# A change to a kernel

A Trainium2 kernel in raw Bass. Each change is traced through the code before it is run; then its result is given, and at the end why.

## The inputs

From the reference program:

~~~python
kernel_name = 'mk_gps_d2_gnn_r8_40cd40'
~~~

The reference program's inputs, by name, type and shape:

~~~text
x: float32 [1250, 512]
src: int32 [40000]
dst: int32 [40000]
edge_attr_8: float32 [40000, 8]
L0_gnn_Wq: float32 [512, 512]
L0_gnn_bq: float32 [512]
L0_gnn_Wk: float32 [512, 512]
L0_gnn_bk: float32 [512]
L0_gnn_Wv: float32 [512, 512]
L0_gnn_bv: float32 [512]
L0_gnn_Wo: float32 [512, 512]
L0_gnn_bo: float32 [512]
L0_gnn_ln_att_g: float32 [512]
L0_gnn_ln_att_b: float32 [512]
L0_gnn_ln_ff_g: float32 [512]
L0_gnn_ln_ff_b: float32 [512]
L0_gnn_W1: float32 [1024, 512]
L0_gnn_b1: float32 [1024]
L0_gnn_W2: float32 [512, 1024]
L0_gnn_b2: float32 [512]
L0_mix_Wq: float32 [512, 8, 64]
L0_mix_bq: float32 [8, 64]
L0_mix_Wk: float32 [512, 8, 64]
L0_mix_bk: float32 [8, 64]
L0_mix_Wv: float32 [512, 8, 64]
L0_mix_bv: float32 [8, 64]
L0_mix_Wo: float32 [8, 64, 512]
L0_mix_bo: float32 [512]
L0_mix_ln1_scale: float32 [512]
L0_mix_ln1_bias: float32 [512]
L0_mix_W1: float32 [512, 256]
L0_mix_b1: float32 [256]
L0_mix_W2: float32 [256, 512]
L0_mix_b2: float32 [512]
L0_mix_ln2_scale: float32 [512]
L0_mix_ln2_bias: float32 [512]
L0_ffn_ln_g: float32 [512]
L0_ffn_ln_b: float32 [512]
L0_ffn_Wq: float32 [512, 512]
L0_ffn_Wk: float32 [512, 512]
L0_ffn_Wv: float32 [512, 512]
L0_ffn_Wo: float32 [512, 512]
L0_ffn_qn_g: float32 [64]
L0_ffn_kn_g: float32 [64]
L0_ffn_gate_W: float32 [512, 8]
L0_ffn_gate_b: float32 [8]
L0_ffn_W1: float32 [8, 512, 256]
L0_ffn_b1: float32 [8, 256]
L0_ffn_W2: float32 [8, 256, 512]
L0_ffn_b2: float32 [8, 512]
L1_gnn_W_gcn: float32 [512, 512]
L1_gnn_b_gcn: float32 [512]
L1_gnn_W_dense: float32 [512, 512]
L1_gnn_b_dense: float32 [512]
L1_mix_w_qkv: float32 [1536, 512]
L1_mix_w_proj: float32 [512, 512]
L1_mix_b_proj: float32 [512]
L1_mix_w_q: float32 [8, 64]
L1_mix_w_k: float32 [8, 64]
L1_ffn_w_q: float32 [512, 512]
L1_ffn_keys: float32 [8, 256, 2, 32]
L1_ffn_weight_down_embed: float32 [8192, 512]
L1_ffn_weight_up_embed: float32 [8192, 512]
~~~

## The kernel

This version passes the check below. Parts that the changes do not touch are left out, as marked.

~~~python
from contextlib import ExitStack
import concourse.bass as bass
from concourse import mybir
ALU = mybir.AluOpType
ACT = mybir.ActivationFunctionType
AX_X = mybir.AxisListType.X
F32 = mybir.dt.float32
I32 = mybir.dt.int32
U32 = mybir.dt.uint32
BF16 = mybir.dt.bfloat16
F16 = mybir.dt.float16
KEY_HIGH = 2048.0
NODES = 1250
TP = 125
TILES = NODES // TP
C = 512
KC = C // 128
HEADS = 8
DH = C // HEADS
PAIRS = HEADS // 2
EDGES = 40000
EP = 128
EC = 320
USED = -(-EDGES // EP)
# ... lines 25 to 30 left out
ROW = HEADS + 1
CELLS = NODES * NODES
TABLE_ROWS = 1564032
# ... lines 34 to 46 left out
SLOT = 5120
def gps_two_layers(nc, d):
    ctx = ExitStack()
    with ctx:
        def sem(name):
            return ctx.enter_context(nc.semaphore(name))
        TOP = 53200
        arena = ctx.enter_context(nc.sbuf_tensor("arena", [128, TOP], F32))
        banks = ctx.enter_context(nc.psum_tensor("banks", [128, 8 * BANK], F32))
# ... lines 56 to 58 left out
            def take(self, n):
                self.at += n
                assert self.at <= self.end, (self.at, self.end)
                return arena[:, self.at - n:self.at]
        def bank(b, n=1):
            return banks[:, b * BANK:(b + n) * BANK]
# ... lines 65 to 70 left out
        def tok(t, n=1):
            return slice(t * TP, (t + n) * TP)
        X = rows(arena[:, 0:SLOT])
        XN = rows(arena[:, SLOT:2 * SLOT])
        slot = [arena[:, (2 + i) * SLOT:(3 + i) * SLOT] for i in range(4)]
        BIG = 6 * SLOT
        SMALL = 42480
        const = Space(SMALL, TOP)
        ident = const.take(128)
# ... lines 80 to 89 left out
        s_dve = sem("dve_step")
# ... lines 91 to 101 left out
        def link(dve, ins):
            steps["dve"] += 1
            ins.then_inc(s_dve, 1)
            dve.wait_ge(s_dve, steps["dve"])
# ... lines 106 to 109 left out
        def leave_stage(eng, name):
            steps[name] += 1
            eng.drain().then_inc(s_stage, 1)
            eng.wait_ge(s_stage, 3 * steps[name])
        def pass_stage(eng, name):
            steps[name] += 1
            eng.drain().then_inc(s_stage, 1)
# ... lines 117 to 146 left out
        def transpose_tile(dst, src):
            for k in range(KC):
                last = nc.tensor.transpose(dst[:, k, :], src[:, k * 128:(k + 1) * 128], ident[0:TP, 0:TP])
# ... lines 150 to 154 left out
        def unused_products(dst, moving, n):
            for _ in range(n):
                nc.tensor.matmul(dst, ident[0:moving.shape[0], :], moving, start=True, stop=True)
        def load(eng, dst, name, s):
# ... lines 159 to 161 left out
            eng.dma_start(dst, src).then_inc(s, 16)
        EVEN = 112
        def spread(eng, dst, src, s):
            eng.dma_start(dst[0:EVEN], src[0:EVEN]).then_inc(s, 16)
            eng.dma_start(dst[EVEN:TP], src[EVEN:TP]).then_inc(s, 16)
        ZERO_LINE, ZERO_LINES = 576, 8
        zeros = arena[:, BIG:BIG + ZERO_LINE]
        s_table0 = sem("first_of_table_zeroed")
        s_table1 = sem("rest_of_table_zeroed")
        TC = 2 * UP
        TURNS = EC // TC
        KEYS_AT = TOP - 4 * UP * EP
        LINES = 2 * TURNS
# ... lines 175 to 179 left out
        edge = Space(36864, SMALL)
        vals = edge.take(EC * ROW)
        key = edge.take(EC)
        cell = edge.take(EC)
        away = edge.take(EC)
        later = edge.take(2 * EP)
        spill = edge.take(2 * GE)
        repeats = edge.take(TC)
        in_prev, in_next, key2 = (edge.take(UP) for _ in range(3))
        in_even = [edge.take(EP // 2).bitcast(BF16) for _ in range(UP)]
# ... lines 190 to 201 stand in the diff
        parts3 = marks.take((EC + 1) * ROW * 3 // 2 + 1).bitcast(BF16)
        by_part = parts3[:, 3 * ROW:3 * ROW + EC * ROW * 3].rearrange("p (n w) -> p n w", w=3)
        top_keys = Space(KEYS_AT, TOP)
        keyrow = [[top_keys.take(UP * EP) for _ in range(2)] for _ in range(2)]
# ... lines 206 to 212 left out
        s_part = sem("weight_parts_ready")
        s_wide = sem("key_lines_spread")
        s_row = sem("key_rows_copied")
        s_same = sem("equal_keys_marked")
# ... lines 217 to 222 stand in the diff
        s_bias_in = sem("bias_rows_spread")
        s_bias_out = sem("bias_rows_copied")
        def bias_bank(i):
            return bank(BIAS_BANKS[i % 4] if i < MIX_BIASES else 2 + i - MIX_BIASES)
        def spread_bias(pe, i):
            if 4 <= i < MIX_BIASES:
                pe.wait_ge(s_bias_out, i - 3)
            for half in range(2):
                r = 2 * i + half
                last = nc.tensor.matmul(bias_bank(i)[0:TP, half * C // 2:(half + 1) * C // 2],
                                        ident[0:2 * BIASES, r:r + 1].to_broadcast([2 * BIASES, TP]), bias_rows,
                                        start=True, stop=True)
            last.then_inc(s_bias_in, 1)
        def copy_bias(act, i, row):
            act.wait_ge(s_bias_in, i + 1)
            nc.scalar.activation(row[0:TP, :], bias_bank(i)[0:TP, :], ACT.Copy).then_inc(s_bias_out, 1)
        def const_pool(pool):
            nc.gpsimd.memset(zeros, 0.0).then_inc(s_const, 1)
            nc.gpsimd.memset(ident, 0.0)
# ... lines 242 to 247 stand in the diff
            pool.wait_ge(s_const, 2)
            nc.gpsimd.affine_select(out=ident, in_=ident, compare_op=ALU.not_equal, fill=1.0, base=0,
                                    pattern=[[-1, 128]], channel_multiplier=1)
            own = later[0:EP, 0:EP]
            nc.gpsimd.affine_select(out=own, in_=own, compare_op=ALU.is_gt, fill=0.0, base=0,
                                    pattern=[[-1, EP]], channel_multiplier=1).then_inc(s_const, 1)
        def const_sp(sp):
            sp.dma_start(src_i[0:EP, :].bitcast(I32), d["src"]).then_inc(s_sd_in, 16)
            sp.dma_start(dst_i[0:EP, :].bitcast(I32), d["dst"]).then_inc(s_sd_in, 16)
            sp.dma_start(bias_rows, d["L0_bias_rows"]).then_inc(s_sd_in, 16)
            sp.dma_start(bias[0:EP, 0:EC * HEADS], d["edge_attr_8"]).then_inc(s_bias, 16)
            spread(sp, X[0:TP, :, :].rearrange("p t c -> p (t c)"), d["x"], s_x)
        ZERO = EP * ZERO_LINES * ZERO_LINE
        ZERO_PARTS = TABLE_ROWS * ROW // ZERO
        ZERO_REST = (TABLE_ROWS * ROW - ZERO_PARTS * ZERO) // EP
        REST_LINES = 9
        assert EP * ZERO_REST + ZERO_PARTS * ZERO == TABLE_ROWS * ROW and ZERO_REST % REST_LINES == 0
        ZERO_FIRST = 2
        FIRST_ROWS = ZERO_FIRST * ZERO // ROW
        ZEROED_FIRST = 16 * (ZERO_FIRST + 1)
        ZEROED_REST = 16 * (ZERO_PARTS - ZERO_FIRST) + 1
        def zero_part(sp, n, s):
            flat = d["table"].rearrange("r w -> (r w)")
            sp.dma_start(flat[n * ZERO:(n + 1) * ZERO].rearrange("(p r a) -> p r a", p=EP, r=ZERO_LINES),
                         zeros.unsqueeze(1).to_broadcast([EP, ZERO_LINES, ZERO_LINE])).then_inc(s, 16)
        def zero_table(sp):
            sp.wait_ge(s_const, 1)
            flat = d["table"].rearrange("r w -> (r w)")
            for n in range(ZERO_FIRST):
                zero_part(sp, n, s_table0)
            sp.dma_start(flat[ZERO_PARTS * ZERO:TABLE_ROWS * ROW].rearrange("(p r a) -> p r a", p=EP, r=REST_LINES),
# ... lines 279 to 284 left out
        def table_zeroed(eng):
            eng.wait_ge(s_table0, ZEROED_FIRST)
            eng.wait_ge(s_table1, ZEROED_REST)
        def key_rows_act(act):
            act.wait_ge(s_keyT, 2)
            nc.scalar.activation(keysT[:, 0:4 * EP], bank(2), ACT.Copy)
            nc.scalar.activation(keysT[:, 4 * EP:KEY_BLOCKS * EP], bank(4)[:, 0:EP], ACT.Copy).then_inc(s_keyT, 1)
            act.wait_ge(s_wide, 1)
            nc.scalar.activation(keyrow[1][1][0:EP, (UP - 1) * EP:UP * EP], bank(5)[0:EP, 0:EP],
                                 ACT.Copy).then_inc(s_row, 1)
# ... lines 295 to 297 left out
        def spread_key(dst, c):
            b, k = divmod(c % EC, BLOCK_KEYS)
# ... lines 300 to 310 left out
        def copy_row(act, h):
# ... lines 312 to 317 left out
            nc.scalar.activation(keyrow[n % 2][half][0:EP, :], line_bank(h)[0:EP, :], ACT.Copy).then_inc(s_row, 1)
        def edges_dve(dve):
            dve.wait_ge(s_sd_in, 48)
            dve.wait_ge(s_const, 3)
            nc.vector.tensor_copy(key[0:EP, :], dst_i[0:EP, :].bitcast(I32))
            nc.vector.tensor_copy(spill[0:EP, GE:2 * GE], spill[0:EP, 0:GE].bitcast(I32))
            link(dve, nc.vector.tensor_copy(src_f[0:EP, :], src_i[0:EP, :].bitcast(I32)))
            link(dve, nc.vector.scalar_tensor_tensor(out=key[0:EP, :], in0=key[0:EP, :], scalar=float(NODES),
# ... lines 326 to 331 stand in the diff
            by_block = key[0:EP, :].rearrange("p (b c) -> p b c", c=BLOCK_KEYS)
            link(dve, nc.vector.tensor_scalar(key_halves[0:EP, :, 0, :], by_block, 1.0 / KEY_HIGH, None, ALU.mult))
            nc.vector.scalar_tensor_tensor(out=key_halves[0:EP, :, 1, :], in0=key_halves[0:EP, :, 0, :], scalar=-KEY_HIGH,
                                           in1=by_block, op0=ALU.mult, op1=ALU.add).then_inc(s_keyT, 1)
            nc.vector.tensor_tensor(away[0:EP, :].rearrange("p (g c) -> p g c", c=GE),
                                    spill[0:EP, GE:2 * GE].unsqueeze(1).to_broadcast([EP, GROUPS, GE]),
                                    key[0:EP, :].rearrange("p (g c) -> p g c", c=GE), ALU.subtract)
            by_edge = vals[0:EP, :].rearrange("p (c w) -> p c w", w=ROW)
            nc.vector.memset(by_edge[:, :, HEADS:ROW], 1.0)
            nc.vector.tensor_reduce(hmax[0:EP, 0:1], key[0:EP, 0:EARLY * TC], AX_X, ALU.max)
            dve.wait_ge(s_bias, 16)
            by_head = bias[0:EP, 0:EC * HEADS].rearrange("p (c h) -> p h c", h=HEADS)
            nc.vector.tensor_reduce(hmax[0:EP, 1:9], by_head, AX_X, ALU.max).then_inc(s_hstep, 1)
            dve.wait_ge(s_hstep, 2)
            link(dve, nc.vector.tensor_reduce(hmax[0:9, 9:10], bank(0)[0:9, 0:EP], AX_X, ALU.max))
            nc.vector.tensor_scalar(hmax[0:9, 16:24], ident[0:9, 1:9], hmax[0:9, 9:10], None,
                                    ALU.mult).then_inc(s_hstep, 1)
            link(dve, nc.vector.tensor_scalar(hmax[0:1, 32:33], hmax[0:1, 9:10], float(FIRST_ROWS), float(ZEROED_REST),
                                              ALU.is_ge, ALU.mult))
            nc.vector.tensor_scalar(hmax[0:1, 33:34].bitcast(U32), hmax[0:1, 32:33], 1.0, None, ALU.max)
            dve.wait_ge(s_hstep, 4)
            link(dve, nc.vector.tensor_copy(hmax[0:EP, 24:32], bank(1)[0:EP, 0:8]))
            flat = bias[0:EP, 0:EC * HEADS].rearrange("p (c h) -> p c h", h=HEADS)
            nc.vector.tensor_tensor(flat, flat, hmax[0:EP, 24:32].unsqueeze(1).to_broadcast([EP, EC, HEADS]),
                                    ALU.subtract).then_inc(s_hstep, 1)
        def rest_left(dve, w):
            dve.wait_ge(s_part, 4 + 2 * w)
            left = (vals, rest)[w - 1]
            nc.vector.tensor_tensor(rest[0:EP, FIRST_VALS:], left[0:EP, FIRST_VALS:EC * ROW],
                                    by_part[0:EP, FIRST_VALS:, w - 1], ALU.subtract).then_inc(s_part, 1)
        def mark(dve, n):
# ... lines 363 to 369 left out
            for k in range(UP):
# ... lines 371 to 373 left out
                nc.vector.scalar_tensor_tensor(
                    out=in_even[k][0:EP, :], in0=row(2 * k, 1), scalar=key[0:EP, c:c + 1], in1=later[0:EP, 0:EP],
                    op0=ALU.is_equal, op1=ALU.mult, accum_out=repeats[0:EP, 2 * k:2 * k + 1])
                last = nc.vector.scalar_tensor_tensor(
                    out=odd_prev[k][0:EP, :], in0=row(2 * k, 1), scalar=key[0:EP, c + 1:c + 2],
# ... lines 379 to 382 left out
            odd_keys = key[0:EP, cols_n].rearrange("p (k c) -> p k c", c=2)[:, :, 1]
# ... lines 384 to 394 left out
            nc.vector.scalar_tensor_tensor(out=repeats[0:EP, :], in0=repeats[0:EP, :], scalar=0.0,
                                           in1=away[0:EP, cols_n], op0=ALU.is_gt, op1=ALU.mult).then_inc(s_first, 1)
# ... lines 397 to 399 left out
        def settle(dve, n):
            dve.wait_ge(s_sum, n + 1)
            nc.vector.tensor_reduce(total[0:EP, :], sums_bank(n)[0:EP, 0:TC * ROW * 3]
                                    .rearrange("p (n w) -> p n w", w=3), AX_X, ALU.add).then_inc(s_first, 1)
# ... lines 404 to 425 left out
        def weight_part(act, w, first):
# ... lines 427 to 429 left out
            nc.scalar.activation(by_part[0:EP, span, w], (vals, rest)[w > 0][0:EP, span], ACT.Copy).then_inc(s_part, 1)
        def edges_act(act):
# ... lines 432 to 435 left out
            by_edge = vals[0:EP, :].rearrange("p (c w) -> p c w", w=ROW)
# ... lines 437 to 447 left out
        def parts_pool(pool):
            pool.wait_ge(s_hstep, 5)
            need = nc.gpsimd.value_load(hmax[0:1, 33:34].bitcast(U32), min_val=1, max_val=ZEROED_REST)
# ... lines 451 to 456 left out
        def edges_pe(pe):
# ... lines 458 to 468 left out
            nc.tensor.transpose(bank(0)[0:9, 0:EP], hmax[0:EP, 0:9], ident[0:EP, 0:EP]).then_inc(s_hstep, 1)
# ... lines 470 to 479 left out
        def edges_pool(pool):
# ... lines 481 to 483 left out
            for c in range(USED):
# ... lines 485 to 487 left out
                    pool.wait_ge(s_group, c // TC + 1)
                if c >= 2:
                    pool.wait_ge(s_scat[c % 2], 16 * (c // 2))
# ... lines 491 to 496 stand in the diff
        wm = Space(4 * SLOT, 6 * SLOT)
        wq_m, wk_m, wv_m = (chunks(wm.take(KC * C), C) for _ in range(3))
        wo_m = chunks(wm.take(KC * C), C)
# ... lines 500 to 640 left out
        def mix_act(act):
            for t in range(TILES + 1):
                if t < TILES:
# ... lines 644 to 646 left out
                    nc.scalar.activation(xT_m[t % 2], chunks(bank(0)[:, :], TP), ACT.Copy).then_inc(m_xT, 1)
# ... lines 648 to 653 left out
                if t >= 1:
                    act.wait_ge(m_tq, t)
                    nc.scalar.activation(qT_m[:, :, tok(t - 1)], chunks(bank(5)[:, :], TP), ACT.Copy).then_inc(m_qT, 1)
# ... lines 657 to 659 left out
            for t in range(TILES):
# ... lines 661 to 663 left out
                nc.scalar.activation(xT_m[t % 2], chunks(bank(4)[:, :], TP), ACT.Copy).then_inc(m_aT, 1)
# ... lines 665 to 667 left out
            def hT(t):
# ... lines 669 to 671 left out
                nc.scalar.activation(xT_m[t % 2], chunks(bank(t % 2)[:, :], TP), ACT.Copy).then_inc(m_hT, 1)
# ... lines 673 to 817 left out
        g_s = sem("gnn_row_scores_ready")
# ... lines 819 to 826 left out
        fold = Space(BIG, 33792)
        wgd_out, bias_out = chunks(fold.take(KC * C), C), fold.take(C)
# ... lines 829 to 837 left out
        s_fold = sem("folded_weights_stored")
        f_step = sem("fold_step")
# ... lines 840 to 847 left out
        def gnn_sp(sp):
# ... lines 849 to 851 left out
            sp.wait_ge(s_sum, TURNS)
        def gnn_dve(dve):
# ... lines 854 to 866 left out
            for t in range(TILES):
# ... lines 868 to 874 left out
                if t + 2 < TILES:
                    z(t + 2)
                n = GNN_TURN + t
                if t >= 1:
# ... lines 879 to 884 stand in the diff
            nc.vector.memset(eye32, 0.0)
            link(dve, nc.vector.memset(shiftT, 0.0))
            for s in (0, 64):
                nc.vector.tensor_copy(pick[s:s + 8, :, :],
                                      ident[s:s + 8, s:s + 8].unsqueeze(2).to_broadcast([8, HEADS, TP]))
            nc.vector.memset(eye32[:, 0:64:33], 1.0)
            for h in range(HEADS):
                r = 32 * (h % 4) + h // 4
                last = nc.vector.tensor_copy(pick8[:, DH * h:DH * (h + 1)], ident[:, r:r + 1].to_broadcast([128, DH]))
            last.then_inc(g_pick, 1)
            by_part_max = part_max[0:TP, :].rearrange("p (t j e c) -> p t j e c", t=TILES, j=PAIRS, e=2)
            for u, (t, j, a, b) in enumerate(MAX_UNITS):
                dve.wait_ge(g_s, u + 1)
                both = banks[0:TP, 2 * (u % 4) * BANK:(2 * (u % 4) + 2) * BANK].rearrange("p (e n) -> p e n", e=2)
                nc.vector.tensor_reduce(by_part_max[:, t, j, :, u % 3], both[:, :, 0:b - a], AX_X,
                                        ALU.max).then_inc(g_mx, 1)
            dve.wait_ge(g_mx, len(MAX_UNITS))
            link(dve, nc.vector.tensor_reduce(shift_g[0:TP, :], part_max[0:TP, :].rearrange("p (h c) -> p h c", c=3),
                                              AX_X, ALU.max))
# ... lines 904 to 906 left out
        def gnn_act(act):
# ... lines 908 to 920 left out
            for t in range(TILES):
# ... lines 922 to 929 left out
                nc.scalar.activation(qT_g[:, :, tok(t)], chunks(bank(5)[:, :], TP), ACT.Copy, scale=DH ** -0.5)
                nc.scalar.activation(kT_g[:, :, tok(t)], chunks(bank(6)[:, :], TP), ACT.Copy).then_inc(g_qkT, 1)
            act.wait_ge(g_pick, 1)
            act.wait_ge(g_shift, 2)
            for b in range(3):
                n = min(4, TILES - 4 * b)
                for s in (0, 64):
                    last = nc.scalar.activation(
                        shiftT[s:s + 8, 4 * b * TP:(4 * b + n) * TP].rearrange("p (b n) -> p b n", n=TP),
                        bank(b)[0:8, 0:128 * n].rearrange("p (b n) -> p b n", n=128)[:, :, 0:TP], ACT.Copy)
            last.then_inc(g_shift, 1)
            leave_stage(act, "ACT")
        def gnn_pe(pe):
# ... lines 943 to 959 left out
            for t in range(TILES):
                pe.wait_ge(z_cols, t + 1)
                for j, w in enumerate((wq_g, wk_g, wv_g)):
# ... lines 963 to 966 left out
                    if j == 0:
                        if t >= 1:
                            sum_repeats(pe, n - 1)
                        if n < TURNS:
                            spread_line(pe, 2 * n)
                        if t + 1 < TILES:
# ... lines 973 to 978 stand in the diff
            pe.wait_ge(s_group, TURNS)
            for u, (t, j, a, b) in enumerate(MAX_UNITS):
                if u >= 4:
                    pe.wait_ge(g_mx, u - 3)
                for e in range(2):
                    last = nc.tensor.matmul(bank(2 * (u % 4) + e)[0:TP, 0:b - a],
                                            qT_g[64 * e:64 * e + 64, j, tok(t)], kT_g[64 * e:64 * e + 64, j, a:b],
                                            start=True, stop=True)
                last.then_inc(g_s, 1)
            pe.wait_ge(g_shift, 1)
            for t in range(TILES):
                last = nc.tensor.transpose(bank(t // 4)[0:8, 128 * (t % 4):128 * (t % 4) + TP],
                                           shift_g[0:TP, 8 * t:8 * t + 8], ident[0:TP, 0:TP])
# ... lines 992 to 994 left out
        CHUNK = 2 * TP
        CHUNKS = NODES // CHUNK
        PER = 2 * TILES
        UNITS = CHUNKS * PER
        ADDS = PER - 2
        BLOCKS = CHUNKS * TILES
        RING, PRING = 3, 3
        w2_g = chunks(slot[3], C, HID // 128)
        space = Space(3 * SLOT, 4 * SLOT)
        psum_g = [space.take(PAIRS * 2 * CHUNK).rearrange("p (j n) -> p j n", j=PAIRS) for _ in range(2)]
        w1_most, w1_last = arena[:, 30600:30600 + 3 * HID], space.take(HID)
# ... lines 1006 to 1011 stand in the diff
        P_g = [space.take(4 * CHUNK) for _ in range(PRING)]
        rden = space.take(CHUNK)
        s_tab = [sem(f"table_block_loaded_{i}") for i in range(RING)]
# ... lines 1015 to 1019 left out
        a_p = sem("att_weights_ready")
        a_sum = sem("att_weights_summed")
        a_pv = sem("att_values_added")
# ... lines 1023 to 1033 left out
        def unit_scores(m):
            at = (4 + 2 * (m % 2)) * BANK
            return banks[0:TP, at:at + 2 * BANK].rearrange("p (e n) -> p e n", e=2)[:, :, 0:2 * CHUNK]
        def place(m):
            c, r = divmod(m, PER)
            b, h = divmod(r, 2)
            return c, b, h
        def weights_of(m):
            c, b, h = place(m)
# ... lines 1043 to 1048 stand in the diff
            eng.wait_ge(s_tab[i % RING], 32 * (i // RING + 1))
        def att_sp(sp):
            sp.dma_start(wo_g.rearrange("p k n -> p (k n)"), d["L0_gnn_Wo"]).then_inc(s_wo_g, 16)
            for w, n in ((dense_left, "L1_gnn_W_gcnT"), (dense_right, "L1_gnn_W_dense")):
                sp.dma_start(w.rearrange("p k n -> p (k n)"), d[n]).then_inc(s_fw[0], 16)
# ... lines 1054 to 1066 stand in the diff
                sp.wait_ge(a_cc, i + 1)
                spread(sp, adj_v[c][:, :, tok(b)], count_g[i % 2][0:TP, :, :], s_adj[i % 2])
# ... lines 1069 to 1080 stand in the diff
            sp.wait_ge(a_s, UNITS)
            sp.dma_start(w2_g.rearrange("p k n -> p (k n)"), d["L0_gnn_W2"]).then_inc(s_wf, 16)
            for v in range(2):
                sp.wait_ge(s_adj[v], 32 * BLOCKS // 2)
        def att_dve(dve):
            def inverse(c):
                dve.wait_ge(a_den, c + 1)
                link(dve, nc.vector.tensor_scalar(rden, bank(3)[:, 0:CHUNK], 1e-37, None, ALU.max))
                nc.vector.reciprocal(rden, rden).then_inc(a_r, 1)
            def divide(c, half):
                dve.wait_ge(a_raw, c + 1)
                dve.wait_ge(a_bc, 2 * c + half + 1)
                part = qT_g[:, 2 * half:2 * half + 2, sources(c)]
                nc.vector.tensor_tensor(part, bank(3)[:, 0:2 * CHUNK].rearrange("p (j n) -> p j n", j=2), part,
# ... lines 1095 to 1102 left out
            for m in range(UNITS):
                c, b, h = place(m)
# ... lines 1105 to 1107 left out
                if b == 0:
                    if m == 0:
                        dve.wait_ge(f_step, 5)
                    if c >= 2:
                        dve.wait_ge(a_den, c - 1)
                else:
                    k = m - 2 * (c + 1)
                    if k >= PRING:
                        dve.wait_ge(a_sum, k - PRING + 1)
                        dve.wait_ge(a_pv, k - PRING + 2 * ((k - PRING) // ADDS + 1) + 1)
                dve.wait_ge(a_e, m + 1)
# ... lines 1119 to 1126 stand in the diff
                    for half in range(2):
                        if r == SPREAD[half] + 1:
                            divide(c - 1, half)
                    for u in range(2):
                        if r == OUT[u] + 2:
                            add(c - 1, u)
            inverse(CHUNKS - 1)
            for half in range(2):
                divide(CHUNKS - 1, half)
            for u in range(2):
# ... lines 1137 to 1154 stand in the diff
                nc.scalar.activation(qT_g[:, :, sources(c)].rearrange("p (b j) n -> p b j n", j=2),
                                     banks[:, 0:2 * BANK].rearrange("p (b n) -> p b n", b=2)[:, :, 0:2 * CHUNK]
                                     .rearrange("p b (j n) -> p b j n", j=2), ACT.Copy).then_inc(a_raw, 1)
            def gather(i):
                c, b = divmod(i, TILES)
# ... lines 1160 to 1166 stand in the diff
                if i >= 2:
                    act.wait_ge(s_adj[i % 2], 32 * (i // 2))
                nc.scalar.activation(count_g[i % 2][0:TP, :, :],
                                     bank(2)[0:TP, 0:CHUNK].rearrange("p (u n) -> p u n", u=2),
                                     ACT.Copy).then_inc(a_cc, 1)
            for m in range(UNITS):
                c, b, h = place(m)
# ... lines 1174 to 1188 left out
        def att_pe(pe):
            pe.wait_ge(s_wo_g, 16)
            pe.wait_ge(g_shift, 3)
            def scores(m):
                c, b, h = place(m)
                at = 4 + 2 * (m % 2)
                if m >= 2:
                    pe.wait_ge(a_p, m - 1)
                for s in range(2):
                    for e in range(2):
                        nc.tensor.matmul(bank(at + e)[0:TP, CHUNK * s:CHUNK * (s + 1)],
                                         kT_g[64 * e:64 * e + 64, 2 * h + s, tok(b)],
                                         qT_g[64 * e:64 * e + 64, 2 * h + s, sources(c)],
                                         start=(s == 0), stop=False, skip_group_check=True)
                for s in range(2):
                    for e in range(2):
                        last = nc.tensor.matmul(bank(at + e)[0:TP, CHUNK * s:CHUNK * (s + 1)],
                                                pick[64 * e:64 * e + 64, 2 * (2 * h + s) + e, :],
                                                shiftT[64 * e:64 * e + 64, sources(c)],
                                                start=False, stop=(s == 1), skip_group_check=True)
                last.then_inc(a_s, 1)
            def values(m):
                c, b, h = place(m)
                if b == 0 and h == 0 and c >= 1:
                    pe.wait_ge(a_raw, c)
                pe.wait_ge(a_p, m + 1)
                for s in range(2):
                    for e in range(2):
                        head = 2 * (2 * h + s) + e
                        last = nc.tensor.matmul(
                            bank(h)[64 * e:64 * e + 64, CHUNK * s:CHUNK * (s + 1)],
                            V_g[0:TP, b, DH * head:DH * (head + 1)],
                            weights_of(m)[:, CHUNK * (2 * s + e):CHUNK * (2 * s + e + 1)],
                            start=(b == 0 and s == 0), stop=(b == TILES - 1 and s == 1), skip_group_check=True)
                last.then_inc(a_pv, 1)
            def counts(i):
# ... lines 1225 to 1227 left out
                for u in range(2):
                    last = nc.tensor.transpose(bank(2)[0:TP, u * TP:(u + 1) * TP],
                                               plain_g[i % 2][0:TP, u * TP:(u + 1) * TP], ident[0:TP, 0:TP])
                last.then_inc(a_ct, 1)
            def denominators(c):
                pe.wait_ge(a_sum, ADDS * (c + 1))
                if c >= 1:
                    pe.wait_ge(a_x1, 2 * c)
                for a in range(2):
                    for g in range(4):
                        j, e = divmod(4 * a + g, 2)
                        last = nc.tensor.matmul(bank(3)[32 * g:32 * g + 32, 0:CHUNK], eye32[0:TP, 32 * a:32 * a + 32],
                                                psum_g[c % 2][0:TP, j, CHUNK * e:CHUNK * (e + 1)],
                                                start=(a == 0), stop=(a == 1), tile_position=(0, 32 * g), skip_group_check=True)
                last.then_inc(a_den, 1)
            def spread_inverses(c, half):
# ... lines 1244 to 1247 left out
                for v in range(2):
                    j = 2 * half + v
                    last = nc.tensor.matmul(bank(3)[:, CHUNK * v:CHUNK * (v + 1)], pick8[:, 128 * j:128 * (j + 1)],
                                            rden, start=True, stop=True)
                last.then_inc(a_bc, 1)
            def out(c, u):
                pe.wait_ge(a_at, 2 * c + 2)
                if u == 1:
                    pe.wait_ge(a_x1, 2 * c + 1)
                project(bank(3)[0:TP, :], qT_g[:, :, tok(2 * c + u)], wo_g).then_inc(a_wo, 1)
# ... lines 1258 to 1266 stand in the diff
                r = m % PER
                if m + 2 < UNITS:
                    scores(m + 2)
                values(m)
# ... lines 1271 to 1418 left out
        def fold_sp(sp):
# ... lines 1420 to 1422 left out
            sp.wait_ge(f_step, 8)
            sp.dma_start(d["aq"], aq_out).then_inc(s_fold, 16)
            sp.dma_start(d["wqd"], wqd_out).then_inc(s_fold, 16)
        def fold_dve(dve):
# ... lines 1427 to 1429 left out
            nc.vector.tensor_copy(wq_diag.rearrange("p k h -> p (k h)")[64:128, 1:KC * HEADS:10],
                                  wq_col[64:128, :]).then_inc(f_step, 1)
# ... lines 1432 to 1436 left out
        def fold_dense_pe(pe):
# ... lines 1438 to 1440 left out
            nc.tensor.matmul(bank(0)[0:1, :], ones[0:2, 0:1], both_bias[0:2, :], start=False, stop=True).then_inc(f_step, 1)
            for m in range(1, KC):
                if m == KC - 1:
                    pe.wait_ge(f_step, 2)
                last = fold_part(bank(m), m, dense_left, dense_right)
            last.then_inc(f_step, 1)
            fold_part(bank(0), 0, dense_left, dense_right).then_inc(f_step, 1)
        def fold_dense_act(act):
            act.wait_ge(f_step, 1)
            nc.scalar.activation(bias_out[0:1, :], bank(0)[0:1, :], ACT.Copy).then_inc(f_step, 1)
            act.wait_ge(f_step, 3)
            for m in range(1, KC):
                nc.scalar.activation(wgd_out[:, m, :], bank(m), ACT.Copy)
            act.wait_ge(f_step, 4)
            nc.scalar.activation(wgd_out[:, 0, :], bank(0), ACT.Copy).then_inc(f_step, 1)
        def fold_query_pe(pe, between):
            pe.wait_ge(f_step, 6)
# ... lines 1458 to 1466 left out
            last.then_inc(f_step, 1)
        def fold_query_act(act):
            act.wait_ge(f_step, 7)
            nc.scalar.activation(aq_out, bank(5)[:, 0:KC * HEADS], ACT.Copy)
            nc.scalar.activation(wqd_out, banks[:, 6 * BANK:8 * BANK], ACT.Copy,
                                 scale=1.0 / (1.0 + 1e-5) ** 0.5).then_inc(f_step, 1)
        def ffn_dve(dve):
# ... lines 1474 to 1487 left out
            def squares_summed(t):
                for which in range(2):
                    dve.wait_ge(c_sq, 2 * t + which + 1)
                    n = 2 * t + which
                    nc.vector.tensor_reduce(ss[0:TP, n * HEADS:(n + 1) * HEADS],
                                            sq_c[which][0:TP, :].rearrange("p (h n) -> p h n", h=HEADS),
                                            AX_X, ALU.add).then_inc(c_ss, 1)
# ... lines 1495 to 1573 left out
        def ffn_pe(pe):
            def turn_qk(t):
                for which in range(2):
                    pe.wait_ge(c_n, 2 * t + which + 1)
                    if t == 0:
                        pe.wait_ge(f_step, 8)
# ... lines 1580 to 1649 left out
        def causal_pool(pool):
# ... lines 1651 to 1654 left out
            nc.gpsimd.affine_select(out=own, in_=own, compare_op=ALU.is_ge, fill=NEG, base=0,
                                    pattern=[[-1, TP]], channel_multiplier=1).then_inc(s_const, 1)
# ... lines 1657 to 1670 left out
        def causal_dve(dve):
# ... lines 1672 to 1705 left out
            nc.vector.tensor_copy(pick8_c[0:8, :].rearrange("p (h n) -> p h n", h=HEADS),
                                  ident[0:8, 0:8].unsqueeze(2).to_broadcast([8, HEADS, DH])).then_inc(s_zeroed, 1)
# ... lines 1708 to 1720 left out
        def causal_act(act):
            act.wait_ge(s_fold, 16 * 4)
# ... lines 1723 to 1731 left out
            def copies(p, i):
# ... lines 1733 to 1735 left out
                for e in range(2):
                    n = block_at(p) + 2 * i + e
                    act.wait_ge(b_tp, n + 1)
                    nc.scalar.activation(
                        pT_c[e][0:TP, b0:b1, :], bank(4 + e)[0:TP, 0:128 * (b1 - b0)]
                        .rearrange("p (b n) -> p b n", n=128)[:, :, 0:TP], ACT.Copy).then_inc(b_pt, 1)
            def values_out(t):
                act.wait_ge(b_pv, values_at(PAIRS * (t + 1)))
                nc.scalar.activation(aT_c, chunks(bank(6)[:, :], TP), ACT.Copy).then_inc(b_act, 1)
            def inverses(t):
                act.wait_ge(b_pe, 4 * t + TURNED)
                nc.scalar.activation(rT_c[0:HEADS, 0:TP], bank(7)[0:HEADS, 0:TP], ACT.Copy).then_inc(b_act, 1)
            def projected(t):
                act.wait_ge(b_pe, 4 * t + PROJECTED)
                nc.scalar.activation(yT[:, :, tok(t)], chunks(bank(7)[:, :], TP), ACT.Copy).then_inc(b_act, 1)
# ... lines 1751 to 1769 left out
        def causal_pe(pe):
# ... lines 1771 to 1804 left out
            def turn_inverses(t):
# ... lines 1806 to 1808 left out
                nc.tensor.transpose(bank(7)[0:HEADS, 0:TP], rden_c[0:TP, :], ident[0:TP, 0:TP]).then_inc(b_pe, 1)
# ... lines 1810 to 2120 left out
        def l1_sp(sp):
            sp.wait_ge(s_fold, 16 * 4)
            sp.dma_start(wgd_n.rearrange("p k n -> p (k n)"), d["wgd"]).then_inc(s_wn, 16)
# ... lines 2124 to 2127 left out
            sp.dma_start(bias_n, d["l1_bias"][0].partition_broadcast(128)).then_inc(s_wn, 16)
# ... lines 2129 to 2217 left out
        def l1_act(act):
# ... lines 2219 to 2222 left out
            for r in range(2):
                for j, (a, b) in enumerate(CH):
                    act.wait_ge(o_pe, 10 * r + j + 1)
                    nc.scalar.activation(lg_n[:, a:b], bank(5 + j)[0:STRIPS, 0:b - a], ACT.Copy).then_inc(o_act, 1)
# ... lines 2227 to 2242 left out
        def turned_row(act, n):
            act.wait_ge(n_tz, n + 1)
            t = n % TILES
            nc.scalar.activation(xnT[:, :, tok(t)], chunks(bank(n % 2), TP), ACT.Copy).then_inc(n_zT, 1)
# ... lines 2247 to 2251 left out
        def l1_pe(pe):
            pe.wait_ge(s_wn, 16 * 9)
            def h(t):
                if t >= 2:
                    pe.wait_ge(n_hs, t - 1)
                project(bank(t % 2)[0:TP, :], xnT[:, :, tok(t)], wgd_n).then_inc(n_hd, 1)
# ... lines 2258 to 2351 left out
        def last_pool(pool):
            pool.wait_ge(s_stage, L1_STAGE)
            for t in range(TILES):
# ... lines 2355 to 2360 left out
                nc.gpsimd.tensor_copy(f0_p[t % 2][0:TP, :], i0_p[t % 2][0:TP, :].bitcast(U32)).then_inc(p_ps, 1)
# ... lines 2362 to 2415 left out
        def last_dve(dve):
# ... lines 2417 to 2478 left out
            def largest_numbers(t):
                dve.wait_ge(p_ps, number(t))
                nc.vector.tensor_reduce(fmax_p[t % 2][0:TP, :], by_head(f0_p[t % 2], TOPK), AX_X, ALU.max).then_inc(p_dv, 1)
# ... lines 2482 to 2561 left out
        def last_act(act):
# ... lines 2563 to 2567 left out
            def copy_rows(t):
# ... lines 2569 to 2571 left out
                nc.scalar.activation(zT_p[t % 2], chunks(bank(0), TP), ACT.Copy).then_inc(p_zT, 1)
            def copy_queries(t):
# ... lines 2574 to 2576 left out
                nc.scalar.activation(qT_p[t % 2], chunks(bank(1), TP, 2), ACT.Copy, scale=bn_scale).then_inc(p_qT, 1)
# ... lines 2578 to 2584 left out
            def scale_tile(t):
# ... lines 2586 to 2588 left out
                nc.scalar.activation(y_p[0:TP, :], tile_bank(t), ACT.Copy, scale=dinv[0:TP, t:t + 1]).then_inc(p_ao, 1)
            def copy_out(t):
# ... lines 2591 to 2593 left out
                nc.scalar.activation(o_p[0:TP, :], bank(3)[0:TP, :], ACT.Copy).then_inc(p_ao, 1)
# ... lines 2595 to 2776 left out
def scratch(nc, d):
    d["table"] = nc.dram_tensor("edge_table", (TABLE_ROWS, ROW), F32).ap()
    d["adj"] = nc.dram_tensor("adjacency", (NODES, NODES), F32).ap()
    d["wgd"] = nc.dram_tensor("gcn_dense_weights", (128, KC * C), F32).ap()
    d["aq"] = nc.dram_tensor("global_query_weights", (128, KC * HEADS), F32).ap()
    d["wqd"] = nc.dram_tensor("expert_down_weights", (128, KC * KEYS), F32).ap()
    d["l1_bias"] = nc.dram_tensor("l1_bias", (1, C), F32).ap()
# ... lines 2784 to 2851 left out
~~~

## The check

Each version is built for the chip and then run in the instruction-level simulator with its race detector on. The run must end, and the outputs must be finite and agree with the reference within bounds. A version can fail by a data race, a semaphore race, a deadlock, NaN or inf, wrong values, a read of memory that it has not written, or a refusal by the build. The simulator fills memory that was never written with NaN and refuses most reads of bytes that still belong to an earlier tile. The race detector takes semaphore waits and drains, with what follows from them, as order. Queue order serves between TensorE's matmuls and transposes, except in the row-tile case below; on another engine it does not order a compute instruction's write after an earlier compute instruction's read, whatever the distance. It also counts as data races, when nothing orders them, two engines on one PSUM bank and 32-partition quadrant, reads included; two matmuls from different row tiles of one tiling mode into one bank and quadrant; and two Pool instructions in which different Q7 cores both read or both write the same 16 partitions, the cores being counted from each operand's start partition. A wait on an engine's compute instruction covers its earlier compute instructions. Most reads of SBUF or PSUM bytes last written under another tensor's name are refused, padding included.

## Change 1, to the kernel above

~~~diff
--- before.py
+++ after.py
@@ -190,12 +190,15 @@
         odd_prev = [edge.take(EP // 2).bitcast(BF16) for _ in range(UP)]
         odd_next = [edge.take(EP).bitcast(BF16) for _ in range(UP + 1)]
         total = edge.take(TC * ROW)
+        pair_of = edge.take(EC // 2).bitcast(BF16)
+        pairs_needed = edge.take(4)
         early = Space(2 * SLOT, 3 * SLOT)
         bias = early.take(EC * HEADS)
         src_i, dst_i, src_f = (early.take(EC) for _ in range(3))
         key_halves = early.take(EC).bitcast(F16).rearrange("p (b w c) -> p b w c", b=KEY_BLOCKS, w=2)
         ident16 = early.take(EP // 2).bitcast(F16)
         hmax = early.take(48)
+        pair_i = early.take(EC + 2)
         rest = arena[:, 2 * SLOT:2 * SLOT + EC * ROW]
         FIRST_VALS = PART_TURNS * TC * ROW
         marks = Space(3 * SLOT, 4 * SLOT)
@@ -217,6 +220,7 @@
         s_first = sem("rows_of_repeats_ready")
         s_sum = sem("repeats_summed")
         s_group = sem("turn_done")
+        s_need = sem("columns_needed_step")
         s_scat = [sem(f"columns_scattered_{v}") for v in range(2)]
         MIX_BIASES, BIASES = 9, 13
         BIAS_BANKS = (3, 5, 6, 7)
@@ -242,6 +246,7 @@
             nc.gpsimd.memset(ones, 1.0).then_inc(s_table1, 1)
             nc.gpsimd.iota(spill[0:EP, 0:GE].bitcast(I32), pattern=[[EP, GE]], base=CELLS + PADS + 1,
                            channel_multiplier=1)
+            nc.gpsimd.iota(pair_i[0:EP, :].bitcast(I32), pattern=[[1, EC // 2 + 1], [0, 2]], base=1, channel_multiplier=0)
             nc.gpsimd.memset(parts3[:, 0:3 * ROW], 0.0)
             nc.gpsimd.memset(odd_next[UP], 0.0)
             nc.gpsimd.memset(later, 1.0).then_inc(s_const, 1)
@@ -326,6 +331,7 @@
                                                      in1=src_f[0:EP, :], op0=ALU.mult, op1=ALU.add))
             nc.vector.tensor_scalar(key[0:EP, :], key[0:EP, :], 1.0, None, ALU.add).then_inc(s_key, 1)
             nc.vector.tensor_copy(ident16, ident)
+            nc.vector.tensor_copy(pair_of[0:EP, :], pair_i[0:EP, 1:EC + 1].bitcast(I32))
             nc.vector.tensor_scalar(key_pick[0:BLOCK_KEYS, :], ident[0:BLOCK_KEYS, 0:BLOCK_KEYS], KEY_HIGH, None, ALU.mult)
             nc.vector.tensor_copy(key_pick[BLOCK_KEYS:128, :], ident[BLOCK_KEYS:128, BLOCK_KEYS:128])
             dve.wait_ge(s_key, 1)
@@ -491,6 +497,32 @@
                 pool.indirect_dma_start(
                     d["table"], bass.IndirectOffsetOnAxis(ap=cell[0:EP, c:c + 1].bitcast(U32), axis=0),
                     vals[0:EP, c * ROW:(c + 1) * ROW], None, compute_op=ALU.add).then_inc(s_scat[c % 2], 16)
+        SOON_TILES = 8
+        SOON_KEY = float(SOON_TILES * TP * NODES + 1)
+        ALL_EVEN, ALL_ODD = 16 * -(-USED // 2), 16 * (USED // 2)
+        needed_even, needed_odd = (pairs_needed[0:1, 2 + v:3 + v].bitcast(U32) for v in range(2))
+        def count_columns_dve(dve):
+            link(dve, nc.vector.scalar_tensor_tensor(out=away[0:EP, 0:USED], in0=key[0:EP, 0:USED], scalar=SOON_KEY,
+                                                     in1=pair_of[0:EP, 0:USED], op0=ALU.is_lt, op1=ALU.mult))
+            nc.vector.tensor_reduce(pairs_needed[0:EP, 0:1], away[0:EP, 0:USED], AX_X, ALU.max).then_inc(s_need, 1)
+        def turn_columns_pe(pe):
+            pe.wait_ge(s_need, 1)
+            nc.tensor.matmul(bank(7)[0:1, 256:256 + EP], pairs_needed[0:EP, 0:1], ident[0:EP, 0:EP],
+                             start=True, stop=True).then_inc(s_need, 1)
+        def needed_columns_dve(dve):
+            dve.wait_ge(s_need, 2)
+            link(dve, nc.vector.tensor_reduce(pairs_needed[0:1, 0:1], bank(7)[0:1, 256:256 + EP], AX_X, ALU.max))
+            link(dve, nc.vector.tensor_scalar(pairs_needed[0:1, 1:2], pairs_needed[0:1, 0:1], 16.0, 1.0, ALU.mult, ALU.max))
+            nc.vector.tensor_scalar(needed_even, pairs_needed[0:1, 1:2], float(ALL_EVEN), None, ALU.min).then_inc(s_need, 1)
+            nc.vector.tensor_scalar(needed_odd, pairs_needed[0:1, 1:2], float(ALL_ODD), None, ALU.min).then_inc(s_need, 1)
+        def soon_filled(sp):
+            sp.wait_ge(s_need, 4)
+            even = nc.sync.value_load(needed_even, min_val=1, max_val=ALL_EVEN)
+            odd = nc.sync.value_load(needed_odd, min_val=1, max_val=ALL_ODD)
+            sp.wait_ge(s_scat[0], even)
+            sp.wait_ge(s_scat[1], odd)
+            for v in range(2):
+                sp.wait_ge(s_scat[v], 16 * (CLEAR // 2))
         def table_filled(eng):
             eng.wait_ge(s_scat[0], 16 * -(-USED // 2))
             eng.wait_ge(s_scat[1], 16 * (USED // 2))
@@ -879,6 +911,10 @@
                     settle(dve, n - 1)
                 if n < TURNS:
                     mark(dve, n)
+                if n == TURNS - 1:
+                    count_columns_dve(dve)
+                if n == TURNS:
+                    needed_columns_dve(dve)
             for t in range(TILES):
                 nc.vector.tensor_tensor(XN[0:TP, t, :], XN[0:TP, t, :], bo_g[0:TP, :], ALU.add)
             nc.vector.memset(pick, 0.0)
@@ -973,6 +1009,8 @@
                             turn(t + 1)
                     if j == 1 and n < TURNS:
                         spread_line(pe, 2 * n + 1)
+                    if j == 1 and n == TURNS:
+                        turn_columns_pe(pe)
                 after(t)
             pe.wait_ge(g_qkT, TILES)
             pe.wait_ge(g_ev, 3 * TILES)
@@ -1006,6 +1044,10 @@
         w1_g = [w1_most[:, k * HID:(k + 1) * HID] for k in range(3)] + [w1_last]
         space = Space(33792, SMALL)
         ring = [space.take(CHUNK * ROW).rearrange("p (n w) -> p n w", w=ROW) for _ in range(RING)]
+        aside = arena[:, BIG:BIG + CHUNK * ROW].rearrange("p (n w) -> p n w", w=ROW)
+        CLEAR = 160
+        assert 33792 + 2 * CHUNK * ROW <= 36864 + CLEAR * ROW
+        DVE_SUMS = 8
         count_g = [space.take(CHUNK).rearrange("p (u n) -> p u n", u=2) for _ in range(2)]
         space = Space(BUF, BUF + 4616)
         plain_g = [space.take(CHUNK) for _ in range(2)]
@@ -1043,6 +1085,8 @@
             if b == 0:
                 return psum_g[c % 2][0:TP, 2 * h:2 * h + 2, :].rearrange("p s n -> p (s n)")
             return P_g[(m - 2 * (c + 1)) % PRING][0:TP, :]
+        def edge_block(i):
+            return aside if i < TILES and i % RING == RING - 1 else ring[i % RING]
         def sources(c):
             return slice(c * CHUNK, (c + 1) * CHUNK)
         def block_loaded(eng, i):
@@ -1054,13 +1098,20 @@
             sp.dma_start(both_bias[0:2, :], d["L1_bias_rows"]).then_inc(s_fw[0], 16)
             sp.dma_start(bg_col, d["L1_gnn_b_gcn"]).then_inc(s_fw[0], 16)
             sp.wait_ge(s_stage, 6)
-            table_filled(sp)
+            soon_filled(sp)
             table = d["table"][1:CELLS + 1, :].rearrange("(s n) w -> s n w", n=NODES)
             adj_v = d["adj"].rearrange("(c u p) n -> c p u n", u=2, p=TP)
             def load_block(i):
                 c, b = divmod(i, TILES)
-                spread(sp, ring[i % RING][0:TP, :, :], table[tok(b), sources(c), :], s_tab[i % RING])
+                if i == SOON_TILES:
+                    table_filled(sp)
+                spread(sp, edge_block(i)[0:TP, :, :], table[tok(b), sources(c), :], s_tab[i % RING])
             for i in range(RING):
+                if i == RING - 1:
+                    sp.wait_ge(f_step, 5)
+                    sp.dma_start(d["wgd"], wgd_out.rearrange("p k n -> p (k n)")).then_inc(s_fold, 16)
+                    sp.dma_start(d["l1_bias"], bias_out[0:1, :]).then_inc(s_fold, 16)
+                    sp.wait_ge(s_fold, 32)
                 load_block(i)
             for i in range(BLOCKS):
                 c, b = divmod(i, TILES)
@@ -1069,12 +1120,7 @@
                 if i + RING < BLOCKS:
                     sp.wait_ge(a_p, 2 * (i + 1))
                     load_block(i + RING)
-                if i == TILES:
-                    sp.wait_ge(f_step, 5)
-                    sp.dma_start(d["wgd"], wgd_out.rearrange("p k n -> p (k n)")).then_inc(s_fold, 16)
-                    sp.dma_start(d["l1_bias"], bias_out[0:1, :]).then_inc(s_fold, 16)
                 if i == 2 * TILES:
-                    sp.wait_ge(s_fold, 32)
                     sp.dma_start(w1_most, d["L0_gnn_W1"][:, 0:3 * HID]).then_inc(s_wf, 16)
                 if i == 3 * TILES:
                     sp.dma_start(w1_last, d["L0_gnn_W1"][:, 3 * HID:4 * HID]).then_inc(s_wf, 16)
@@ -1119,8 +1165,10 @@
                 nc.vector.tensor_tensor(
                     weights_of(m).rearrange("p (s e n) -> p s e n", s=2, e=2),
                     unit_scores(m).rearrange("p e (s n) -> p s e n", s=2),
-                    ring[(c * TILES + b) % RING][0:TP, :, 4 * h:4 * h + 4].rearrange("p n (s e) -> p s e n", s=2),
+                    edge_block(c * TILES + b)[0:TP, :, 4 * h:4 * h + 4].rearrange("p n (s e) -> p s e n", s=2),
                     ALU.mult).then_inc(a_p, 1)
+                if 2 <= m - 1 < 2 + DVE_SUMS:
+                    sum_weights(nc.vector, dve, m - 1)
                 if c >= 1:
                     if r == DEN + 2:
                         inverse(c - 1)
@@ -1137,18 +1185,19 @@
                 add(CHUNKS - 1, u)
             dve.wait_ge(a_x1, TILES)
             leave_stage(dve, "DVE")
+        def sum_weights(ops, eng, m):
+            c, b, h = place(m)
+            eng.wait_ge(a_p, m + 1)
+            if b == 1:
+                eng.wait_ge(a_pv, m - 1)
+            else:
+                eng.wait_ge(a_sum, m - 2 * (c + 1) - 1)
+            total_p = psum_g[c % 2][0:TP, 2 * h:2 * h + 2, :].rearrange("p s n -> p (s n)")
+            ops.tensor_tensor(total_p, total_p, weights_of(m), ALU.add).then_inc(a_sum, 1)
         def att_pool(pool):
-            for m in range(UNITS):
-                c, b, h = place(m)
-                if b == 0:
-                    continue
-                pool.wait_ge(a_p, m + 1)
-                if b == 1:
-                    pool.wait_ge(a_pv, m - 1)
-                else:
-                    pool.wait_ge(a_sum, m - 2 * (c + 1) - 1)
-                total_p = psum_g[c % 2][0:TP, 2 * h:2 * h + 2, :].rearrange("p s n -> p (s n)")
-                nc.gpsimd.tensor_tensor(total_p, total_p, weights_of(m), ALU.add).then_inc(a_sum, 1)
+            for m in range(2 + DVE_SUMS, UNITS):
+                if place(m)[1]:
+                    sum_weights(nc.gpsimd, pool, m)
         def att_act(act):
             def copied(c):
                 act.wait_ge(a_pv, PER * (c + 1))
@@ -1160,7 +1209,7 @@
                 block_loaded(act, i)
                 if i >= 2:
                     act.wait_ge(a_ct, i - 1)
-                nc.scalar.activation(plain_g[i % 2][0:TP, :], ring[i % RING][0:TP, :, HEADS], ACT.Copy,
+                nc.scalar.activation(plain_g[i % 2][0:TP, :], edge_block(i)[0:TP, :, HEADS], ACT.Copy,
                                      accum_out=degree_parts[0:TP, CHUNKS * b + c:CHUNKS * b + c + 1]).then_inc(a_ca, 1)
             def count_out(i):
                 act.wait_ge(a_ct, i + 1)
@@ -1258,9 +1307,8 @@
             scores(0)
             scores(1)
             fold_dense_pe(pe)
-            table_filled(pe)
             pe.wait_ge(f_step, 5)
-            for n in range(7):
+            for n in range(3):
                 nc.tensor.matmul(bank(3)[0:TP, :], ident[0:TP, 0:TP], V_g[0:TP, n, :], start=True, stop=True)
             for m in range(UNITS):
                 c, b, h = place(m)
~~~

### Trace

1. The diff, hunk by hunk.
- Edge space: adds `pair_of` (160 words) and `pairs_needed` (4). Early space: adds `pair_i` (322). New semaphore `s_need`.
- Pool: an iota into `pair_i`. DVE: a copy to `pair_of`.
- New functions: `count_columns_dve`, `turn_columns_pe` (bank 7, columns 256 to 383), `needed_columns_dve`, `soon_filled`.
- GNN loops: DVE calls the count at n == TURNS-1 and the finish at n == TURNS. PE calls its part at j == 1, n == TURNS.
- Attention: `aside` at BIG, `CLEAR` = 160, `DVE_SUMS` = 8, `edge_block`.
- SP: `soon_filled` first, `table_filled` before block 8, and the `wgd`/`l1_bias` stores moved before block 2.
- DVE adds weights for units 2 to 9, and Pool starts at unit 10.
- PE: `table_filled(pe)` removed, 7 unused matmuls become 3.

2. Space. Early: 2560 + 960 + 320 + 64 + 48 + 322 = 4274 words of 5120. In the edge space, the fixed arrays take 4096 words and 1520 remain. The old items fit only with UP = 4 (UP = 5 needs 1523 before `spill`), so TC = 8 and TURNS = 40. They sum to 5340 + 2·GE. The table has 1531 rows past the cells, so 128·GE rows of spill force GE ≤ 11. The new total is at most 5340 + 22 + 164 = 5526 words, 22104 bytes of 22464. It fits.

3. Do the pair numbers match the scatter counts? The iota gives 1,1,2,2,3,3..., and reading from index 1 gives column c the value (c+1)//2 + 1. Column 0 has 1, column 1 has 2, column 2 has 2, column 312 has 157. Even column 2k needs 16(k+1) and gets exactly that. Odd column 2k+1 needs k+1 and gets k+2, one more than needed. Clamps are 2512 and 2496. Values to 161 are exact in bf16. `SOON_KEY` = 1250001, and destinations below 1000 have keys up to 1250000. Blocks 0 to 7 read just those rows. `pair_i` is written before the `later` memset that signals `s_const`, and DVE waits for 3.

4. Ring memory against scatters still reading `vals` and `cell`. `ring[0]` is 33792 to 36042 and `ring[1]` ends at 38292. Column 160 of `vals` starts at 38304. `sp.wait_ge(s_scat[v], 16 * (CLEAR // 2))` waits for 1280, covering columns 0 to 159. `ring[2]` (38292 to 40542) is first loaded at i = 11, after `table_filled(sp)` at i = 8. `count_g` starts at 40542, past `cell`, which ends at 40384. It covers parts of `away` and `later`, whose DVE readers finished before stage 6.

5. `aside` is 30720 to 32970, over `wgd_out` and part of `bias_out`. SP waits for `f_step` 5, stores both, waits `s_fold` 32, then loads block 2. The dense weights that lead to step 5 are requested earlier by SP, so this wait forms no cycle in the printed lines. `w1_most` at i = 20 follows `a_p` ≥ 42, beyond block 8.

6. The count on DVE at t = 8. `sum_repeats(pe, n - 1)` is unconditional for t ≥ 1, and all 40 turns must be summed, so GNN_TURN = 31. Thus n = 39 at t = 8 and n = 40 at t = 9. `count_columns_dve` overwrites `away` column 312, which `mark(39)` read. That read increments `s_first`; the lines that follow it (397 to 399) are left out, so its closing wait cannot be confirmed here.

7. Bank 7 in the GNN stage. At t = 9, j = 1, PE writes `bank(7)[0:1, 256:256 + EP]` after `s_need` 1. DVE waits `s_need` 2 and reads that PSUM in `nc.vector.tensor_reduce(pairs_needed[0:1, 0:1], bank(7)[0:1, 256:256 + EP], ...)`. The producer-to-reader direction is ordered. Who writes bank 7 next, and does that write wait for the read?

8. After its t loop PE runs `pe.wait_ge(g_qkT, TILES)`, `pe.wait_ge(g_ev, 3 * TILES)` and `pe.wait_ge(s_group, TURNS)`, then the score units. Unit u uses banks 2(u%4) and 2(u%4)+1:
- u = 0: banks 0, 1
- u = 1: banks 2, 3
- u = 2: banks 4, 5
- u = 3: banks 6, 7
The only wait inside is `if u >= 4: pe.wait_ge(g_mx, u - 3)`. So u = 3, e = 1 writes `bank(7)[0:TP, 0:b - a]` with no further wait. Its partitions include 0, so bank and quadrant 0 match whatever b - a is.

9. Could one of the three waits cover the DVE read? DVE order at t = 9 is `settle(dve, n - 1)`, i.e. settle(39), then `needed_columns_dve(dve)`. Turn 39's completion belongs to settle, ahead of the read; its exact increment is in left-out lines. A wait on it covers earlier DVE work, not later. `needed_columns_dve` is the last thing in the DVE loop body. After the read DVE increments only `s_dve` (waited by DVE) and `s_need` to 3 and 4 (waited only by SP in the attention stage). The XN additions that follow increment nothing. The next DVE increment PE could see is `g_pick` or `g_mx`, and PE does not need either before u = 3. `g_ev` and `g_qkT` concern the tile evacuations, which do not come after this read on DVE. No signal issued after the read reaches PE before u = 3.

10. Does elapsed time help? Units 0 to 2 use other banks and put some matmuls between, but that is timing, not order. The Trainium skill's page "PSUM — Partial Sum Buffer" says a TensorE write and a VectorE read on one bank and quadrant must be guarded by a semaphore. The pair is an unordered cross-engine read and write.

11. The shared `a_sum`. DVE adds m = 2 to 9, increments 1 to 8. Sum 9 is issued after product 10. Pool sum 10 needs `a_p` 11 and `a_sum` 7, so it may run beside DVE sum 9, and either may bring 7 to 8. Pool sum 11 waits `a_p` 12, which follows DVE sum 9, so that one is covered. DVE at m = 12 has k = 10 and waits `a_sum` 8 before rewriting `P_g[1]`, which sum 9 reads. Printed waits there reach only `a_p` 11 through the scores, before sum 9. That wait can be met by the Pool increment: a second, later fault of the semaphore kind.

12. Removed `table_filled(pe)`: PE's following writes are to PSUM banks, none read by scatters. The three unused matmuls to bank 3 follow `f_step` 5, after ACT has copied the bank.

13. Ranking. The bank 7 conflict is in the GNN stage, is unordered on every schedule, and comes before the attention stage where `a_sum` becomes ambiguous. The forecast is a data race between the DVE reduce of bank 7 and the PE score matmul of unit 3, with the semaphore race on `a_sum` behind it.

Verdict before the run: it fails with a data race (chance of passing: 12 in 100).

### Result

The version failed with a data race.

~~~text
PsumBankConflict: PSUM bank conflict (core 0): PE WRITE(banks) and the earlier DVE READ(banks) both use PSUM bank 7, partitions 0-31, and nothing orders them: the earlier instruction is DVE instruction #1088 and engine PE is only synchronized with DVE instructions through #1087.
Prior Instruction I-6890 : DVE TensorReduce wait:S[columns_needed_step]>=2 out=[dt.float32@arena_set+42372:[[53200, 1], [1, 1]]] in=[dt.float32@banks_set+3840:[[4096, 1], [1, 128]]] op=AluOpType.max axis=AxisListType.X  update:S[dve_step]++1
Current Instruction I-12579 :  PE Matmult out=[dt.float32@banks_set+3584:[[4096, 125], [1, 512]]] in=[dt.float32@arena_set+3431650:[[53200, 64], [1, 512]], dt.float32@arena_set+3416290:[[53200, 64], [1, 125]]] start_tensor_calc=True stop_tensor_calc=True tile_size=(64, 128) tile_position=(64, 0)  update:S[gnn_row_scores_ready]++1
~~~

## Trying a fix

Steps 7 to 9 found this: DVE #1088 is the bank 7 reduce, and PE, covered through #1087, writes that bank as unit 3. Only `s_need` 3 or 4 follows the read, so PE must wait for it. Step 11's `a_sum` overlap needs Pool to wait for all `DVE_SUMS`.

~~~diff
--- before.py
+++ after.py
@@ -1016,4 +1016,5 @@
             pe.wait_ge(g_ev, 3 * TILES)
             pe.wait_ge(s_group, TURNS)
+            pe.wait_ge(s_need, 4)
             for u, (t, j, a, b) in enumerate(MAX_UNITS):
                 if u >= 4:
@@ -1196,4 +1197,5 @@
             ops.tensor_tensor(total_p, total_p, weights_of(m), ALU.add).then_inc(a_sum, 1)
         def att_pool(pool):
+            pool.wait_ge(a_sum, DVE_SUMS)
             for m in range(2 + DVE_SUMS, UNITS):
                 if place(m)[1]:
~~~

`s_need` reaches exactly 4 after the DVE reduce, and DVE needs only the PE matmul already issued, so the wait closes the conflict without a cycle. Pool's first increment of `a_sum` then becomes the ninth, after all eight from DVE, so the DVE wait for 8 names sum 9. No space changes. The risk is a later fault in left-out attention lines that the early stop hid, such as a reader that relied on PE's removed table wait. Chance of passing: 77 in 100.

The patched version passed the check.

The run confirms that both waits close without a cycle and that nothing the first stop hid fails the check; it was not run on a chip. The patch cures both faults. Neither hunk was run alone. Pool sum 10 can no longer run beside DVE sum 9, and 3 would do for `s_need`. "Only `s_need` 3 or 4 follows the read" is false: `s_dve`, `g_pick` and `g_mx` increments follow too. "DVE needs only the PE matmul" omits `s_sum` for `settle(39)`.

## Why change 1 failed

The deciding rule, given by the check and the Trainium skill's PSUM page, is that two engines on one bank and quadrant need a semaphore between them. The change added the late DVE read of bank 7; before it, this read did not exist and unit 3 needed no wait for it.

A chip has nothing else ordering the pair. If they overlap, the skill page gives `PSUM_COLLISION` and wrong read data; if the write lands first, the reduce reads scores in place of the pair numbers and the count can be wrong. No run on a chip shows whether real timing reaches either case.

The trace in hindsight. Steps 7 to 9 decided it, and their waits and banks recount correctly.

Step 2 is false in "fit only with UP = 4". Its arithmetic excludes UP = 5 (1523 > 1520) but nothing smaller. The message's address 42372 agrees with UP = 4 and GE = 4, giving 5512 words, so the space verdict stands.

Step 4 is false in saying that `count_g` covers parts of `away` and `later`. Its 500 words run from 40542 to 41042, and with the same UP and GE they cover the end of `away`, all of `later`, `spill`, `repeats`, `in_prev`, `in_next` and `key2`, and part of `in_even`. The patched version keeps this layout and passed.

Step 6 left mark(39)'s read of `away` open on left-out lines; the patched version keeps that code and passed. Step 9 took turn 39's increment from left-out lines, and "through #1087" supports it.

Step 11's second fault recounts: no run showed it failing. Before the change every printed `a_sum` increment came from Pool, so a count named one sum. The patched version restores that by letting Pool start only after the eight DVE increments.

To carry over. When a change borrows a PSUM bank for a small cross-engine step, find the next access to that bank and quadrant by another engine, reads included. Check that it is ordered, directly or through other waits, after a signal that the last borrowed access gives or that its engine gives later on a compute instruction or a drain, and not only after earlier signals.
